# Embedding gather, two-layer pairwise field interaction, and a three-layer top tower

A Trainium2 kernel in raw Bass, and a series of changes to it. Each change is traced through the code, then its result is given.

The kernel handles 2048 samples in 8 rounds of two 128-sample tiles, each tile cut into 4 quarters. GpSimd gathers 39 embedding rows per sample; the vector and scalar engines transpose them and split them into three bf16 parts, which the tensor engine transposes and the scalar engine copies into `x_cols`. For each of the 8 uses of a quarter (seven chunks and one "left"), the tensor engine writes a selection into one of two alternating PSUM buffers `selected_ps`. The vector engine multiplies each chunk's selection by `left`, the tensor engine sums the products into `hidden_ps`, and the scalar engine evacuates PSUM and applies the ReLUs, while two more banks `aux_ps` carry transposes, Gram matrices and the top tower. All order between engines comes from explicit semaphore counts; the vector, scalar and tensor engines each derive most of the values from their own `Count` objects, and the rest come from the round and tile numbers or are constants.

## The inputs

The reference program's inputs, by name, type and shape:

~~~text
dense_ctx: float32 [2048, 16]
ids: int32 [2048, 39]
tbl_0: float32 [1000, 32]
tbl_1: float32 [12500, 32]
tbl_2: float32 [1250, 32]
tbl_3: float32 [1250, 32]
tbl_4: float32 [1000, 32]
tbl_5: float32 [12500, 32]
tbl_6: float32 [1250, 32]
tbl_7: float32 [125000, 32]
tbl_8: float32 [1000, 32]
tbl_9: float32 [1000, 32]
tbl_10: float32 [125000, 32]
tbl_11: float32 [12500, 32]
tbl_12: float32 [125000, 32]
tbl_13: float32 [1250, 32]
tbl_14: float32 [125000, 32]
tbl_15: float32 [1250, 32]
tbl_16: float32 [1000, 32]
tbl_17: float32 [125000, 32]
tbl_18: float32 [1000, 32]
tbl_19: float32 [12500, 32]
tbl_20: float32 [1000, 32]
tbl_21: float32 [1250, 32]
tbl_22: float32 [12500, 32]
tbl_23: float32 [1250, 32]
tbl_24: float32 [1250, 32]
tbl_25: float32 [1250, 32]
tbl_26: float32 [125000, 32]
tbl_27: float32 [1250, 32]
tbl_28: float32 [1250, 32]
tbl_29: float32 [125000, 32]
tbl_30: float32 [1000, 32]
tbl_31: float32 [1000, 32]
tbl_32: float32 [1250, 32]
tbl_33: float32 [12500, 32]
tbl_34: float32 [1250, 32]
tbl_35: float32 [1000, 32]
tbl_36: float32 [1000, 32]
tbl_37: float32 [1000, 32]
tbl_38: float32 [1000, 32]
W_top1: float32 [208, 512]
b_top1: float32 [512]
W_top2: float32 [512, 256]
b_top2: float32 [256]
W_top3: float32 [256, 1]
L0_rec_W1: float32 [1521, 128]
L0_rec_W2: float32 [2496, 128]
~~~

## The kernel

This version passes the check below.

~~~python
from contextlib import ExitStack
import concourse.bass as bass
from concourse import mybir
F32 = mybir.dt.float32
BF16 = mybir.dt.bfloat16
I32 = mybir.dt.int32
ALU = mybir.AluOpType
ACT = mybir.ActivationFunctionType
FIELDS = 39
DIM = 32
BATCH = 2048
TILE = 128
GROUPS = 4
BLOCKS = TILE // GROUPS
ROUNDS = BATCH // (2 * TILE)
QUARTERS = 4
QCOLS = TILE * DIM // QUARTERS
QBLOCKS = BLOCKS // QUARTERS
HALF = QCOLS // 2
HID = 64
FIN2 = 128
COPIES = 3
ROWS = COPIES * FIELDS
SHIFTS = (FIELDS + 1) // 2
CHUNKS = -(-SHIFTS // COPIES)
LAST_ROWS = (SHIFTS - COPIES * (CHUNKS - 1)) * FIELDS
HALF_F = (FIELDS + 1) // 2
PADDED = 2 * HALF_F
GCOLS = 2 * GROUPS * HALF_F
GRAM_BATCHES = (3, 3, 2)
RING = 4
TOP1, TOP2, CTX = 512, 256, 16
M1, M2 = TOP1 // 128, TOP2 // 128
PAIR = 2 * TILE
A_AT = 5
USES = CHUNKS + 1
AUX_ROUND = 2 * (QUARTERS + QUARTERS * (1 + len(GRAM_BATCHES))) + 6
AUX_END = 1 + len(GRAM_BATCHES) + 6
Y_COPY = 2 * (1 + len(GRAM_BATCHES)) + 6
Y_LAST = AUX_END - QUARTERS
class Count:
    def __init__(self, start, n=0):
        self.start, self.n = start, n
    def next(self):
        self.n += 1
        return self.n
    def value(self, n=None):
        return self.start + (self.n if n is None else n)
def aux_start(i):
    return i * AUX_ROUND - (AUX_END - QUARTERS)
def product_rows(chunk):
    return LAST_ROWS if chunk == CHUNKS - 1 else ROWS
def uses_of_quarter():
    return [*range(A_AT), "left", *range(A_AT, CHUNKS)]
def dlrm_tower(nc, dense_t, ids, tables, w1_pairs, w1_mirrored, w1_final, w2_pairs,
               w_top1, b_top1, w_top2, b_top2, w_top3, selection, ident_bf, ident_f, y):
    ctx = ExitStack()
    with ctx:
        def sb(name, shape, dt=F32):
            return ctx.enter_context(nc.sbuf_tensor(name, shape, dt))
        def pb(name, shape, dt=F32):
            return ctx.enter_context(nc.psum_tensor(name, shape, dt))
        def sem(name):
            return ctx.enter_context(nc.semaphore(name))
        w_pair = sb("w_pair", [ROWS, CHUNKS, HID])
        w_mirror = sb("w_mirror", [ROWS, CHUNKS, HID])
        w_final = sb("w_final", [128, HALF_F, HID])
        w_second = sb("w_second", [128, HALF_F, FIN2])
        wt1_z1 = sb("wt1_z1", [128, TOP1])
        wt1_z2 = sb("wt1_z2", [128, TOP1])
        wt1_ctx = sb("wt1_ctx", [CTX, TOP1])
        wt2 = sb("wt2", [128, M1, TOP2])
        wt3 = sb("wt3", [128, M2])
        bias1 = sb("bias1", [128, M1])
        bias2 = sb("bias2", [128, M2])
        select = sb("select", [ROWS, 1 + CHUNKS, 128], BF16)
        eye_bf = sb("eye_bf", [128, 128], BF16)
        eye_f = sb("eye_f", [128, 128])
        ids_sb = [sb(f"ids_sb{p}", [TILE, FIELDS], I32) for p in range(2)]
        x_rows = [sb(f"x_rows{p}", [TILE, FIELDS * DIM]) for p in range(2)]
        x_gd = [sb(f"x_gd{p}", [128, PADDED, BLOCKS]) for p in range(2)]
        x_rest = sb("x_rest", [128, BLOCKS, FIELDS])
        x_parts = sb("x_parts", [128, BLOCKS, COPIES, FIELDS], BF16)
        x_cols = [sb(f"x_cols{p}", [ROWS, QUARTERS, QCOLS], BF16) for p in range(2)]
        left = [sb(f"left{q}", [ROWS, QCOLS]) for q in range(2)]
        product = [sb(f"product{r}", [ROWS, QCOLS]) for r in range(RING)]
        hidden = [sb(f"hidden{q}", [128, HALF]) for q in range(2)]
        hx = sb("hx", [128, BLOCKS, 2 * HID])
        x_diag = sb("x_diag", [128, BLOCKS, 2, GROUPS, HALF_F])
        gram_h = sb("gram_h", [128, HALF_F, PAIR])
        gram_x = sb("gram_x", [128, HALF_F, PAIR])
        z1 = sb("z1", [128, PAIR])
        z2 = sb("z2", [128, PAIR])
        ctx_t = sb("ctx_t", [CTX, PAIR])
        top1 = sb("top1", [128, M1, PAIR])
        top2 = sb("top2", [128, M2, PAIR])
        y_sb = sb("y_sb", [1, PAIR])
        selected_ps = [pb(f"selected_ps{s}", [128, QCOLS]) for s in range(2)]
        hidden_ps = [pb(f"hidden_ps{q}", [128, HALF]) for q in range(2)]
        aux_ps = [pb(f"aux_ps{n}", [128, HALF]) for n in range(2)]
        gathers_begun = sem("gathers_begun")
        consts = sem("consts_loaded")
        ids_loaded = [sem(f"ids_loaded{p}") for p in range(2)]
        gathered = [sem(f"gathered{p}") for p in range(2)]
        ctx_loaded = sem("ctx_loaded")
        cleared = sem("buffers_cleared")
        weights_ready = sem("pair_weights_summed")
        x_turned = sem("x_turned")
        high_ready = sem("high_part_ready")
        rest_ready = sem("rest_ready")
        mid_ready = sem("mid_part_ready")
        parts_ready = sem("x_parts_ready")
        spread = sem("x_spread")
        selected = sem("selected")
        left_copied = sem("left_copied")
        products = sem("products_ready")
        summed = sem("products_summed")
        hidden_copied = sem("hidden_copied")
        aux_ready = sem("aux_ready")
        aux_copied = sem("aux_copied")
        y_free = sem("y_free")
        y_stored = sem("y_stored")
        CONSTS = [
            (w_pair[:], w1_pairs), (w_mirror[:], w1_mirrored), (select[:], selection),
            (eye_bf[:], ident_bf), (eye_f[:], ident_f), (w_final[:], w1_final), (w_second[:], w2_pairs),
            (wt1_z1[0:HID, :], w_top1[0:HID, :]), (wt1_z1[HID:2 * HID, :], w_top1[0:HID, :]),
            (wt1_z2[:], w_top1[HID:HID + FIN2, :]), (wt1_ctx[:], w_top1[HID + FIN2:, :]),
            (wt2[:], w_top2.rearrange("(m p) n -> p m n", p=128)),
            (wt3[:], w_top3), (bias1[:], b_top1), (bias2[:], b_top2),
        ]
        block = ctx.enter_context(nc.Block())
        @block.sync
        def _(sp):
            def load_ids(i, p):
                sp.dma_start(ids_sb[p][:], ids[bass.ds((2 * i + p) * TILE, TILE), :])\
                  .then_inc(ids_loaded[p], 16)
            def load_ctx(i):
                sp.dma_start(ctx_t[:], dense_t[:, bass.ds(i * PAIR, PAIR)]).then_inc(ctx_loaded, 16)
            def store_y(i):
                last = isinstance(i, int) and i == ROUNDS
                sp.wait_ge(aux_copied, aux_start(i) + (Y_LAST if last else Y_COPY))
                sp.dma_start(y[:, bass.ds((i - 1) * PAIR, PAIR)], y_sb[:]).then_inc(y_stored, 16)
                sp.wait_ge(y_stored, 16 * i)
                sp.sem_inc(y_free, 1)
            def round_(i):
                for p in range(2):
                    sp.wait_ge(gathered[p], 16 * FIELDS * i)
                    load_ids(i, p)
                store_y(i)
                load_ctx(i)
            for p in range(2):
                load_ids(0, p)
            for dst, src in CONSTS:
                sp.dma_start(dst, src).then_inc(consts, 16)
            load_ctx(0)
            with sp.Fori(1, ROUNDS) as i:
                round_(i)
            store_y(ROUNDS)
        @block.gpsimd
        def _(pool):
            def gather(i, p, first):
                if not first:
                    pool.wait_ge(x_turned, 2 * i + p - 1)
                pool.wait_ge(ids_loaded[p], 16 * (i + 1))
                pool.sem_inc(gathers_begun, 1)
                for f in range(FIELDS):
                    pool.indirect_dma_start(
                        out=x_rows[p][:, f * DIM:(f + 1) * DIM], out_offset=None,
                        in_=tables[f], in_offset=bass.IndirectOffsetOnAxis(ap=ids_sb[p][:, f:f + 1], axis=0),
                    ).then_inc(gathered[p], 16)
            for p in range(2):
                gather(0, p, True)
            with pool.Fori(1, ROUNDS) as i:
                for p in range(2):
                    gather(i, p, False)
        @block.vector
        def _(dve):
            def turn(i, p):
                dve.wait_ge(gathered[p], 16 * FIELDS * (i + 1))
                nc.vector.transpose(x_gd[p][:, 0:FIELDS, :].rearrange("p f l -> p (f l)"),
                                    x_rows[p][:]).then_inc(x_turned, 1)
            def rest(t, p):
                dve.wait_ge(high_ready, t + 1)
                nc.vector.tensor_tensor(x_rest[:], x_gd[p][:, 0:FIELDS, :].rearrange("p f l -> p l f"),
                                        x_parts[:, :, 0, :], ALU.subtract).then_inc(rest_ready, 1)
            def low(t):
                dve.wait_ge(mid_ready, t + 1)
                nc.vector.tensor_tensor(x_parts[:, :, 2, :], x_rest[:], x_parts[:, :, 1, :],
                                        ALU.subtract).then_inc(parts_ready, 1)
            def round_(i, first=False, last=False):
                sel = Count(2 * QUARTERS * USES * i + 1)
                prod = Count(2 * QUARTERS * CHUNKS * i)
                lefts = Count(2 * QUARTERS * i)
                for p in range(2):
                    more = not (last and p == 1)
                    i_next, p_next = (i, 1) if p == 0 else (i + 1, 0)
                    t_next = 2 * i + p + 1
                    for q in range(QUARTERS):
                        lefts.next()
                        for use in uses_of_quarter():
                            sel.next()
                            if use == "left":
                                continue
                            n = prod.next()
                            rows = product_rows(use)
                            if use == 0:
                                dve.wait_ge(left_copied, lefts.value())
                            skipped = int(not more and q == QUARTERS - 1 and use >= A_AT)
                            dve.wait_ge(selected, sel.value() - skipped)
                            if not first or n > RING:
                                dve.wait_ge(summed, prod.value() - RING)
                            nc.vector.tensor_tensor(
                                product[(n - 1) % RING][0:rows, :], left[q % 2][0:rows, :],
                                selected_ps[sel.n % 2][0:rows, :], ALU.mult).then_inc(products, 1)
                            if more and (q, use) == (0, CHUNKS - 1):
                                if not (first and p == 0):
                                    dve.wait_ge(spread, t_next - 1)
                                turn(i_next, p_next)
                            if more and (q, use) == (1, 3):
                                rest(t_next, p_next)
                            if more and (q, use) == (1, CHUNKS - 1):
                                low(t_next)
            for p in range(2):
                nc.vector.memset(x_gd[p][:, FIELDS:PADDED, :], 0.0).then_inc(cleared, 1)
            nc.vector.memset(hx[:, :, HID + FIELDS:2 * HID], 0.0).then_inc(cleared, 1)
            nc.vector.memset(x_diag[:].rearrange("p l a g f -> p (l a g f)"), 0.0).then_inc(cleared, 1)
            nc.vector.memset(y_sb[:], 0.0).then_inc(y_free, 1)
            dve.wait_ge(consts, 16 * len(CONSTS))
            nc.vector.tensor_tensor(w_pair[:], w_pair[:], w_mirror[:], ALU.add).then_inc(weights_ready, 1)
            turn(0, 0)
            rest(0, 0)
            low(0)
            round_(0, first=True)
            with dve.Fori(1, ROUNDS - 1) as i:
                round_(i)
            round_(ROUNDS - 1, last=True)
        @block.scalar
        def _(act):
            def copy(out, in_):
                return nc.scalar.activation(out, in_, ACT.Copy)
            def high(t, p):
                act.wait_ge(x_turned, t + 1)
                copy(x_parts[:, :, 0, :], x_gd[p][:, 0:FIELDS, :].rearrange("p f l -> p l f"))\
                    .then_inc(high_ready, 1)
            def mid(t):
                act.wait_ge(rest_ready, t + 1)
                copy(x_parts[:, :, 1, :], x_rest[:]).then_inc(mid_ready, 1)
            def spread_x(p):
                copy(hx[:, :, HID:HID + FIELDS], x_gd[p][:, 0:FIELDS, :].rearrange("p f l -> p l f"))
                for g in range(GROUPS):
                    rows = slice(DIM * g, DIM * (g + 1))
                    last = copy(x_diag[rows, :, :, g, :],
                                x_gd[p][rows, :, :].rearrange("p (f a) l -> p l a f", a=2))
                last.then_inc(spread, 1)
            def take_left(sel, q):
                act.wait_ge(selected, sel.value())
                copy(left[q % 2][:], selected_ps[sel.n % 2][0:ROWS, :]).then_inc(left_copied, 1)
            def take_hidden(n_summed, q):
                act.wait_ge(summed, n_summed)
                copy(hidden[q % 2][:], hidden_ps[q % 2][:]).then_inc(hidden_copied, 1)
            def aux(counts, work):
                n = counts.next()
                act.wait_ge(aux_ready, counts.value())
                work(aux_ps[(n - 1) % 2]).then_inc(aux_copied, 1)
            def x_turn(counts, p, q):
                aux(counts, lambda bank: copy(x_cols[p][:, q, :], bank[:].bitcast(BF16)[0:ROWS, :]))
            def hidden_turn(counts, q):
                out = hx[:, q * QBLOCKS:(q + 1) * QBLOCKS, 0:HID].rearrange("p (c m) k -> p m c k", c=2)
                aux(counts, lambda bank: copy(out, bank[:].rearrange("p (m c k) -> p m c k", c=2, k=HID)))
            def grams(counts, p, q, b):
                n = GRAM_BATCHES[b]
                l0 = q * QBLOCKS + sum(GRAM_BATCHES[:b])
                def work(bank):
                    view = bank[:, 0:n * GCOLS].rearrange("p (l a g f) -> p a l g f", a=2, g=GROUPS, f=HALF_F)
                    for to, rows in ((gram_h, 0), (gram_x, HID)):
                        cols = to[:, :, TILE * p:TILE * (p + 1)].rearrange("p f (g l) -> p l g f", g=GROUPS)
                        for a in range(2):
                            last = copy(cols[HID * a:HID * (a + 1), l0:l0 + n, :, :],
                                        view[rows:rows + HID, a, :, :, :])
                    return last
                aux(counts, work)
            def round_end(counts, step, i):
                def relu(out, bank, m0, bias, ms):
                    for k in range(ms):
                        last = nc.scalar.activation(out[:, m0 + k, :], bank[:, k * PAIR:(k + 1) * PAIR],
                                                    ACT.Relu, bias=bias[:, m0 + k:m0 + k + 1])
                    return last
                if step == "z":
                    aux(counts, lambda bank: copy(z2[:], bank[:, 0:PAIR]))
                    aux(counts, lambda bank: copy(z1[:], bank[:, 0:PAIR]))
                elif step == "top1":
                    aux(counts, lambda bank: relu(top1, bank, 0, bias1, 2))
                    aux(counts, lambda bank: relu(top1, bank, 2, bias1, 2))
                elif step == "top2":
                    aux(counts, lambda bank: relu(top2, bank, 0, bias2, 2))
                else:
                    act.wait_ge(y_free, i)
                    aux(counts, lambda bank: copy(y_sb[:], bank[0:1, 0:PAIR]))
            def quarter_end(counts, p, q):
                hidden_turn(counts, q)
                for b in range(len(GRAM_BATCHES)):
                    grams(counts, p, q, b)
            def round_(i, first=False, last=False):
                sel = Count(2 * QUARTERS * USES * i + 1)
                prod = Count(2 * QUARTERS * CHUNKS * i)
                aux_n = Count(QUARTERS if first else aux_start(i))
                for p in range(2):
                    more = not (last and p == 1)
                    i_next, p_next = (i, 1) if p == 0 else (i + 1, 0)
                    t = 2 * i + p
                    for q in range(QUARTERS):
                        before = (p, q - 1) if q else (1 - p, QUARTERS - 1)
                        has_before = not (first and (p, q) == (0, 0))
                        end_of_round = not first and (p, q) == (0, 1)
                        for pos, use in enumerate(uses_of_quarter()):
                            sel.next()
                            if pos == 0:
                                if has_before:
                                    take_hidden(prod.value(), before[1])
                                if q == 1:
                                    spread_x(p)
                                if end_of_round:
                                    round_end(aux_n, "z", i)
                            if pos == 1 and q >= 2 and more:
                                x_turn(aux_n, p_next, 2 * (q - 2))
                            if pos == 2 and q >= 2 and more:
                                x_turn(aux_n, p_next, 2 * (q - 2) + 1)
                            if pos == 2 and q == 1 and more:
                                high(t + 1, p_next)
                            if pos == 3:
                                if has_before:
                                    hidden_turn(aux_n, before[1])
                                if end_of_round:
                                    round_end(aux_n, "top1", i)
                            if pos == 4 and has_before:
                                grams(aux_n, *before, 0)
                            if use == "left" and (more or q < QUARTERS - 1):
                                take_left(sel, q + 1)
                            if pos == 6:
                                if has_before:
                                    grams(aux_n, *before, 1)
                                if end_of_round:
                                    round_end(aux_n, "top2", i)
                                if q == 1 and more:
                                    mid(t + 1)
                            if pos == 7:
                                if has_before:
                                    grams(aux_n, *before, 2)
                                if end_of_round:
                                    round_end(aux_n, "y", i)
                            if use != "left":
                                prod.next()
                return aux_n
            act.wait_ge(cleared, 4)
            act.wait_ge(consts, 16 * len(CONSTS))
            high(0, 0)
            mid(0)
            aux_n = Count(0)
            for q in range(QUARTERS):
                x_turn(aux_n, 0, q)
                if q == 0:
                    take_left(Count(1), 0)
            round_(0, first=True)
            with act.Fori(1, ROUNDS - 1) as i:
                round_(i)
            aux_n = round_(ROUNDS - 1, last=True)
            take_hidden(2 * QUARTERS * CHUNKS * ROUNDS, QUARTERS - 1)
            quarter_end(aux_n, 1, QUARTERS - 1)
            for step in ("z", "top1", "top2", "y"):
                round_end(aux_n, step, ROUNDS)
        @block.tensor
        def _(pe):
            def aux(counts, work, needs=None):
                n = counts.next()
                least = n - 2 if needs is None else max(n - 2, needs)
                if not isinstance(counts.start, int) or counts.start + least > 0:
                    pe.wait_ge(aux_copied, counts.value(least))
                work(aux_ps[(n - 1) % 2]).then_inc(aux_ready, 1)
                return n
            def x_turn(counts, t, p, q):
                if q == 0:
                    pe.wait_ge(parts_ready, t + 1)
                def work(bank):
                    for m in range(QBLOCKS):
                        last = nc.tensor.transpose(
                            bank[:].bitcast(BF16)[0:ROWS, m * 128:(m + 1) * 128],
                            x_parts[:, q * QBLOCKS + m, :, :].rearrange("p c f -> p (c f)"), eye_bf[:])
                    return last
                aux(counts, work)
            def hidden_turn(counts, n_copied, q):
                pe.wait_ge(hidden_copied, n_copied)
                def work(bank):
                    for m in range(HALF // 128):
                        cols = slice(m * 128, (m + 1) * 128)
                        last = nc.tensor.transpose(bank[:, cols], hidden[q % 2][:, cols], eye_f[:])
                    return last
                return aux(counts, work)
            def grams(counts, turned, n_spread, q, b):
                if b == 0:
                    pe.wait_ge(spread, n_spread)
                l0 = q * QBLOCKS + sum(GRAM_BATCHES[:b])
                def work(bank):
                    for m in range(GRAM_BATCHES[b]):
                        last = nc.tensor.matmul(
                            bank[:, m * GCOLS:(m + 1) * GCOLS], hx[:, l0 + m, :],
                            x_diag[:, l0 + m, :, :, :].rearrange("p a g f -> p (a g f)"),
                            start=True, stop=True)
                    return last
                return aux(counts, work, turned)
            def z_step(counts, needs):
                def second(bank):
                    for f in range(HALF_F):
                        last = nc.tensor.matmul(bank[:, 0:PAIR], w_second[:, f, :], gram_h[:, f, :],
                                                start=f == 0, stop=f == HALF_F - 1)
                    return last
                def first_(bank):
                    for f in range(HALF_F):
                        half = f % 2
                        last = nc.tensor.matmul(bank[HID * half:HID * (half + 1), 0:PAIR],
                                                w_final[:, f, :], gram_x[:, f, :],
                                                start=f < 2, stop=f >= HALF_F - 2)
                    return last
                aux(counts, second, needs)
                return aux(counts, first_, needs)
            def top1_step(counts, needs, i):
                pe.wait_ge(ctx_loaded, 16 * i)
                for h in range(2):
                    def work(bank):
                        for k in range(2):
                            cols = slice((2 * h + k) * 128, (2 * h + k + 1) * 128)
                            out = bank[:, k * PAIR:(k + 1) * PAIR]
                            nc.tensor.matmul(out, wt1_z1[:, cols], z1[:], start=True, stop=False)
                            nc.tensor.matmul(out, wt1_z2[:, cols], z2[:], start=False, stop=False)
                            last = nc.tensor.matmul(out, wt1_ctx[:, cols], ctx_t[:], start=False, stop=True)
                        return last
                    n = aux(counts, work, needs)
                return n
            def top2_step(counts, needs):
                def work(bank):
                    for k in range(M2):
                        out = bank[:, k * PAIR:(k + 1) * PAIR]
                        for m in range(M1):
                            last = nc.tensor.matmul(out, wt2[:, m, k * 128:(k + 1) * 128], top1[:, m, :],
                                                    start=m == 0, stop=m == M1 - 1)
                    return last
                return aux(counts, work, needs)
            def y_step(counts, needs):
                def work(bank):
                    for m in range(M2):
                        last = nc.tensor.matmul(bank[0:1, 0:PAIR], wt3[:, m:m + 1], top2[:, m, :],
                                                start=m == 0, stop=m == M2 - 1)
                    return last
                aux(counts, work, needs)
            def select_into(n_selected, what, p, q):
                chunk = 0 if what == "left" else 1 + what
                for h in range(2):
                    last = nc.tensor.matmul(selected_ps[n_selected % 2][:, h * HALF:(h + 1) * HALF],
                                            select[:, chunk, :], x_cols[p][:, q, h * HALF:(h + 1) * HALF],
                                            start=True, stop=True)
                last.then_inc(selected, 1)
            def sum_products(n, chunk, q):
                rows = product_rows(chunk)
                for c in range(2):
                    last = nc.tensor.matmul(hidden_ps[q % 2][HID * c:HID * (c + 1), :],
                                            w_pair[0:rows, chunk, :],
                                            product[(n - 1) % RING][0:rows, c * HALF:(c + 1) * HALF],
                                            start=chunk == 0, stop=chunk == CHUNKS - 1)
                last.then_inc(summed, 1)
            def round_(i, first=False, last=False):
                sel = Count(2 * QUARTERS * USES * i + 1)
                prod = Count(2 * QUARTERS * CHUNKS * i)
                lefts = Count(2 * QUARTERS * i + 1)
                hid = Count(2 * QUARTERS * i)
                aux_n = Count(QUARTERS if first else aux_start(i))
                order = [(p, q, use) for p in range(2) for q in range(QUARTERS) for use in uses_of_quarter()]
                order += [(2, 0, 0), (2, 0, 1)]
                for n_use, (p, q, use) in enumerate(order[:-2]):
                    pos = n_use % USES
                    more = not (last and p == 1)
                    t = 2 * i + p
                    before = (p, q - 1) if q else (1 - p, QUARTERS - 1)
                    has_before = not (first and (p, q) == (0, 0))
                    end_of_round = not first and (p, q) == (0, 1)
                    if use == "left":
                        lefts.next()
                        if more or q < QUARTERS - 1:
                            pe.wait_ge(left_copied, lefts.value())
                    else:
                        n = prod.next()
                        pe.wait_ge(products, prod.value())
                    p2, q2, use2 = order[n_use + 2]
                    if use2 == "left":
                        q2 += 1
                    p2, q2 = p2 + q2 // QUARTERS, q2 % QUARTERS
                    if not (last and p2 == 2):
                        if (q2, use2) in ((0, "left"), (1, "left"), (2, "left"), (3, "left")):
                            if q2 == 0:
                                pe.wait_ge(aux_copied, aux_n.value(x_turned_n))
                        select_into(sel.n + 2 + 1, use2, p2 % 2, q2)
                    sel.next()
                    if use != "left":
                        if use == 0 and (not first or p or q >= 2):
                            pe.wait_ge(hidden_copied, hid.value() - 1)
                        sum_products(n, use, q)
                    if pos == 0 and end_of_round:
                        z_n = z_step(aux_n, gram_n)
                    if pos in (0, 1) and q >= 2 and more:
                        x_turn(aux_n, t + 1, 1 - p, 2 * (q - 2) + pos)
                        x_turned_n = aux_n.n
                    if pos == 2:
                        if has_before:
                            turned_n = hidden_turn(aux_n, hid.value(), before[1])
                        if end_of_round:
                            top_n = top1_step(aux_n, z_n, i)
                    if has_before and pos in (4, 6, 7):
                        b = (4, 6, 7).index(pos)
                        n_spread = t + 1 if q else t
                        gram_n = grams(aux_n, turned_n, n_spread, before[1], b)
                    if end_of_round and pos == 6:
                        top_n = top2_step(aux_n, top_n)
                    if end_of_round and pos == 7:
                        y_step(aux_n, top_n)
                    if pos == USES - 1:
                        hid.next()
                return aux_n
            pe.wait_ge(consts, 16 * len(CONSTS))
            pe.wait_ge(cleared, 4)
            pe.wait_ge(weights_ready, 1)
            aux_n = Count(0)
            for q in range(QUARTERS):
                x_turn(aux_n, 0, 0, q)
                if q == 0:
                    pe.wait_ge(aux_copied, 1)
                    select_into(0, "left", 0, 0)
                    select_into(1, 0, 0, 0)
            pe.wait_ge(aux_copied, QUARTERS)
            pe.wait_ge(left_copied, 1)
            select_into(2, 1, 0, 0)
            round_(0, first=True)
            with pe.Fori(1, ROUNDS - 1) as i:
                round_(i)
            aux_n = round_(ROUNDS - 1, last=True)
            turned_n = hidden_turn(aux_n, 2 * QUARTERS * ROUNDS, QUARTERS - 1)
            for b in range(len(GRAM_BATCHES)):
                gram_n = grams(aux_n, turned_n, 2 * ROUNDS, QUARTERS - 1, b)
            z_n = z_step(aux_n, gram_n)
            top_n = top1_step(aux_n, z_n, ROUNDS)
            top_n = top2_step(aux_n, top_n)
            y_step(aux_n, top_n)
def build(nc, a, out):
    dlrm_tower(nc, a["dense_t"], a["ids"], [a[f"tbl_{f}"] for f in range(FIELDS)], a["w1_pairs"],
               a["w1_mirrored"], a["w1_final"], a["w2_pairs"], a["w_top1"], a["b_top1"], a["w_top2"],
               a["b_top2"], a["w_top3"], a["selection"], a["ident_bf"], a["ident_f"], out)
def lay_out(inputs):
    import numpy as np
    import ml_dtypes
    w1 = np.asarray(inputs["L0_rec_W1"]).reshape(FIELDS, FIELDS, 2 * HID)
    w2 = np.asarray(inputs["L0_rec_W2"]).reshape(FIELDS, HID, FIN2)
    i = np.arange(FIELDS)
    pairs = np.zeros((COPIES, FIELDS, CHUNKS, HID), np.float32)
    mirrored = np.zeros((COPIES, FIELDS, CHUNKS, HID), np.float32)
    selection = np.zeros((COPIES, FIELDS, 1 + CHUNKS, 128), np.float32)
    for a in range(COPIES):
        selection[:, i, 0, a * FIELDS + i] = 1.0
        for c in range(CHUNKS):
            shift = COPIES * c + a
            if shift >= SHIFTS:
                continue
            j = (i + shift) % FIELDS
            pairs[a, :, c] = w1[i, j, :HID]
            if shift:
                mirrored[a, :, c] = w1[j, i, :HID]
            selection[:, j, 1 + c, a * FIELDS + i] = 1.0
    final = np.zeros((HALF_F, 2, HID, HID), np.float32)
    second = np.zeros((HALF_F, 2, HID, FIN2), np.float32)
    for f in range(FIELDS):
        final[f // 2, f % 2, :FIELDS] = w1[:, f, HID:]
        second[f // 2, f % 2] = w2[f]
    arrays = {
        "dense_t": np.asarray(inputs["dense_ctx"]).T,
        "ids": np.asarray(inputs["ids"]),
        "w1_pairs": pairs.reshape(ROWS, CHUNKS, HID),
        "w1_mirrored": mirrored.reshape(ROWS, CHUNKS, HID),
        "w1_final": final.transpose(1, 2, 0, 3).reshape(128, HALF_F, HID),
        "w2_pairs": second.transpose(1, 2, 0, 3).reshape(128, HALF_F, FIN2),
        "w_top1": np.asarray(inputs["W_top1"]),
        "b_top1": np.asarray(inputs["b_top1"]).reshape(M1, 128).T,
        "w_top2": np.asarray(inputs["W_top2"]),
        "b_top2": np.asarray(inputs["b_top2"]).reshape(M2, 128).T,
        "w_top3": np.asarray(inputs["W_top3"]).reshape(M2, 128).T,
        "selection": selection.reshape(ROWS, 1 + CHUNKS, 128).astype(ml_dtypes.bfloat16),
        "ident_bf": np.eye(128, dtype=ml_dtypes.bfloat16),
        "ident_f": np.eye(128, dtype=np.float32),
    }
    for f in range(FIELDS):
        arrays[f"tbl_{f}"] = np.asarray(inputs[f"tbl_{f}"])
    return {k: np.ascontiguousarray(v) for k, v in arrays.items()}
def kernel(**inputs):
    import concourse.bacc as bacc
    from concourse.bass_utils import run_bass_kernel_spmd
    arrays = lay_out(inputs)
    nc = bacc.Bacc("TRN2", target_bir_lowering=False, num_devices=1)
    args = {}
    for name, v in arrays.items():
        args[name] = nc.dram_tensor(f"in_{name}", v.shape, mybir.dt.from_np(v.dtype), kind="ExternalInput").ap()
    out = nc.dram_tensor("y_out", (1, BATCH), F32, kind="ExternalOutput").ap()
    build(nc, args, out)
    r = run_bass_kernel_spmd(nc, [{f"in_{k}": v for k, v in arrays.items()}], core_ids=[0])
    return r.results[0]["y_out"].reshape(BATCH, 1)
~~~

## The check

Each version is built for the chip and then run in the instruction-level simulator with its race detector on. The run must end, and the outputs must be finite and agree with the reference within bounds. A version can fail by a data race (a PSUM bank conflict among them), a semaphore race, a deadlock, NaN or inf, wrong values, a read of memory that it has not written, or a refusal by the build. The simulator fills memory that was never written with NaN and refuses most reads of bytes that still belong to an earlier tile.

## Change 1, to the kernel above

~~~diff
--- before.py
+++ after.py
@@ -53,7 +53,7 @@
 def uses_of_quarter():
     return [*range(A_AT), "left", *range(A_AT, CHUNKS)]
 def dlrm_tower(nc, dense_t, ids, tables, w1_pairs, w1_mirrored, w1_final, w2_pairs,
-               w_top1, b_top1, w_top2, b_top2, w_top3, selection, ident_bf, ident_f, y):
+               w_top1, b_top1, w_top2, b_top2, w_top3, selection, ident, y):
     ctx = ExitStack()
     with ctx:
         def sb(name, shape, dt=F32):
@@ -100,6 +100,7 @@
         aux_ps = [pb(f"aux_ps{n}", [128, HALF]) for n in range(2)]
         gathers_begun = sem("gathers_begun")
         consts = sem("consts_loaded")
+        casts = sem("casts_loaded")
         ids_loaded = [sem(f"ids_loaded{p}") for p in range(2)]
         gathered = [sem(f"gathered{p}") for p in range(2)]
         ctx_loaded = sem("ctx_loaded")
@@ -121,13 +122,13 @@
         y_free = sem("y_free")
         y_stored = sem("y_stored")
         CONSTS = [
-            (w_pair[:], w1_pairs), (w_mirror[:], w1_mirrored), (select[:], selection),
-            (eye_bf[:], ident_bf), (eye_f[:], ident_f), (w_final[:], w1_final), (w_second[:], w2_pairs),
+            (w_pair[:], w1_pairs), (w_mirror[:], w1_mirrored), (eye_f[:], ident), (w_final[:], w1_final), (w_second[:], w2_pairs),
             (wt1_z1[0:HID, :], w_top1[0:HID, :]), (wt1_z1[HID:2 * HID, :], w_top1[0:HID, :]),
             (wt1_z2[:], w_top1[HID:HID + FIN2, :]), (wt1_ctx[:], w_top1[HID + FIN2:, :]),
             (wt2[:], w_top2.rearrange("(m p) n -> p m n", p=128)),
             (wt3[:], w_top3), (bias1[:], b_top1), (bias2[:], b_top2),
         ]
+        CASTS = [(select[:], selection), (eye_bf[:], ident)]
         block = ctx.enter_context(nc.Block())
         @block.sync
         def _(sp):
@@ -168,6 +169,8 @@
                         out=x_rows[p][:, f * DIM:(f + 1) * DIM], out_offset=None,
                         in_=tables[f], in_offset=bass.IndirectOffsetOnAxis(ap=ids_sb[p][:, f:f + 1], axis=0),
                     ).then_inc(gathered[p], 16)
+            for dst, src in CASTS:
+                pool.dma_start(dst, src).then_inc(casts, 16)
             for p in range(2):
                 gather(0, p, True)
             with pool.Fori(1, ROUNDS) as i:
@@ -550,10 +553,9 @@
 def build(nc, a, out):
     dlrm_tower(nc, a["dense_t"], a["ids"], [a[f"tbl_{f}"] for f in range(FIELDS)], a["w1_pairs"],
                a["w1_mirrored"], a["w1_final"], a["w2_pairs"], a["w_top1"], a["b_top1"], a["w_top2"],
-               a["b_top2"], a["w_top3"], a["selection"], a["ident_bf"], a["ident_f"], out)
+               a["b_top2"], a["w_top3"], a["selection"], a["ident"], out)
 def lay_out(inputs):
     import numpy as np
-    import ml_dtypes
     w1 = np.asarray(inputs["L0_rec_W1"]).reshape(FIELDS, FIELDS, 2 * HID)
     w2 = np.asarray(inputs["L0_rec_W2"]).reshape(FIELDS, HID, FIN2)
     i = np.arange(FIELDS)
@@ -588,9 +590,8 @@
         "w_top2": np.asarray(inputs["W_top2"]),
         "b_top2": np.asarray(inputs["b_top2"]).reshape(M2, 128).T,
         "w_top3": np.asarray(inputs["W_top3"]).reshape(M2, 128).T,
-        "selection": selection.reshape(ROWS, 1 + CHUNKS, 128).astype(ml_dtypes.bfloat16),
-        "ident_bf": np.eye(128, dtype=ml_dtypes.bfloat16),
-        "ident_f": np.eye(128, dtype=np.float32),
+        "selection": selection.reshape(ROWS, 1 + CHUNKS, 128),
+        "ident": np.eye(128, dtype=np.float32),
     }
     for f in range(FIELDS):
         arrays[f"tbl_{f}"] = np.asarray(inputs[f"tbl_{f}"])
~~~

`select` and `eye_bf` are now filled from fp32 sources by DMAs on the GpSimd queue, counted on a new semaphore `casts`, and leave the `CONSTS` list. Two things are to be checked: whether every tensor-engine read of `select` and `eye_bf` is ordered after the `CASTS` transfers land, and whether each wait on `consts` still matches the loads that increment it.

The tensor engine first reads `eye_bf` in the opening `x_turn` and `select` in the `select_into` calls behind it, all after `pe.wait_ge(parts_ready, t + 1)`. `low(0)` raises that semaphore, after `mid`, `rest`, `high` and `turn(0, 0)`, and `turn` waits for `gathered[0]` at 16 * 39 = 624, the full count of the first 39 gathers. `gather(1, 0)` waits for `x_turned`, so no later gather can fill this count.

No line waits on `casts`, but both `CASTS` transfers precede those gathers on the GpSimd queue. The Trainium skill's page "DMA: Bandwidth & Descriptors" says that all 16 engines post the increment of a software-generated DMA, and that an engine's increment lands only after every earlier write from that engine. At 624 each engine's `CASTS` writes have therefore landed.

`CONSTS` drops from 15 entries to 13. The sync loop makes one increment of 16 per entry, and the vector, scalar and tensor waits all use `16 * len(CONSTS)`, now 208. The cast sources hold only 0 and 1, which are exact in bf16.

Verdict: it passes the check.

Result: the version passed the check.

## Change 2, to the kernel above

~~~diff
--- before.py
+++ after.py
@@ -359,7 +359,7 @@
             for q in range(QUARTERS):
                 x_turn(aux_n, 0, q)
                 if q == 0:
-                    take_left(Count(1), 0)
+                    take_left(Count(0, 1), 0)
             round_(0, first=True)
             with act.Fori(1, ROUNDS - 1) as i:
                 round_(i)
~~~

The scalar engine's opening `take_left` receives `Count(0, 1)` in place of `Count(1)`, which keeps the awaited value at 1 and changes `sel.n` from 0 to 1. Two things are to be checked: whether `selected_ps[sel.n % 2]` is the buffer that holds the first "left" selection, and whether a `selected` count of 1 orders that copy against the tensor engine's writes to the same buffer.

`select_into(0, "left", 0, 0)` writes `selected_ps[0 % 2]`, so the first left selection is in `selected_ps[0]`. `Count(0, 1)` has `start` 0 and `n` 1. In `take_left` its `value()` is 0 + 1 = 1, and `selected_ps[sel.n % 2]` is `selected_ps[1]`. The copy into `left[0]` therefore takes its rows from the buffer meant for use 0, not from the one that holds the left selection.

On the tensor engine the left call raises `selected` to 1 with its second matmul. The next line, `select_into(1, 0, 0, 0)`, has no wait in front of it; it writes both halves of `selected_ps[1]` and only then raises `selected` to 2. The scalar engine is released at 1, after the left selection and possibly before the second call has signalled anything.

So the scalar read of `selected_ps1` and the tensor write of `selected_ps1` use the same PSUM banks with no semaphore between them. The first wait of the tensor engine on `left_copied` comes after both calls, so it does not hold that write back either.

Verdict: it fails with a data race.

Result: the version failed with a data race.

~~~text
PsumBankConflict: PSUM bank conflict (core 0): Activation READ(selected_ps1) and the earlier PE WRITE(selected_ps1) both use PSUM bank 2, partitions 0-31, and nothing orders them: the earlier instruction is PE instruction #11 and engine Activation is only synchronized with PE instructions through #10. Two engines may not access one 2048-byte PSUM bank within the same 32-partition quadrant at the same time, reads included and whether or not their bytes overlap (here partitions 0-127 on PE and 0-116 on Activation): the bank is one single-ported RAM per partition and the hardware does not arbitrate. On trn2 the NEFF runs to completion and NRT reports TRAINIUM_NC_ERROR_TYPE_PSUM_COLLISION (NRT_EXEC_COMPLETED_WITH_ERR, code 1004), a colliding read can return corrupted data and a colliding Activation or DVE write is mostly dropped; measured for every pairing of a PE write, an Activation read or write and a DVE read or write in one block, clean across quadrants and across banks. Order the two with a semaphore wait, or put them on different banks. (neuron-cc's scheduler fences such pairs, in a pass concourse does not run; Tile serializes the accesses to each PSUM bank.)
[cut]
~~~

## Change 3, to the kernel above

~~~diff
--- before.py
+++ after.py
@@ -205,8 +205,7 @@
                             rows = product_rows(use)
                             if use == 0:
                                 dve.wait_ge(left_copied, lefts.value())
-                            skipped = int(not more and q == QUARTERS - 1 and use >= A_AT)
-                            dve.wait_ge(selected, sel.value() - skipped)
+                            dve.wait_ge(selected, sel.value())
                             if not first or n > RING:
                                 dve.wait_ge(summed, prod.value() - RING)
                             nc.vector.tensor_tensor(
@@ -359,7 +358,7 @@
             for q in range(QUARTERS):
                 x_turn(aux_n, 0, q)
                 if q == 0:
-                    take_left(Count(1), 0)
+                    take_left(Count(0, 1), 0)
             round_(0, first=True)
             with act.Fori(1, ROUNDS - 1) as i:
                 round_(i)
@@ -531,11 +530,11 @@
                 x_turn(aux_n, 0, 0, q)
                 if q == 0:
                     pe.wait_ge(aux_copied, 1)
-                    select_into(0, "left", 0, 0)
-                    select_into(1, 0, 0, 0)
+                    select_into(1, "left", 0, 0)
+                    select_into(2, 0, 0, 0)
             pe.wait_ge(aux_copied, QUARTERS)
             pe.wait_ge(left_copied, 1)
-            select_into(2, 1, 0, 0)
+            select_into(3, 1, 0, 0)
             round_(0, first=True)
             with pe.Fori(1, ROUNDS - 1) as i:
                 round_(i)
~~~

The opening `select_into` calls are renumbered from 1, the first `take_left` gets `Count(0, 1)`, and the vector engine's `selected` wait loses its `skipped` correction. Two things are to be checked: whether `selected` reaches every value the vector engine awaits in the last quarter, and whether `take_left` and the first products read the `selected_ps` buffers that the opening calls fill.

The opening issues 3 selections, seven rounds issue 64 each, and the last round issues 61, because `if not (last and p2 == 2)` drops three. The total is 3 + 448 + 61 = 512. In the last round `sel.start` is 449, so in its last quarter, without `skipped`, use 5 awaits 512 and use 6, at `sel.n` 64, awaits 513. That value never comes, so the final product would park forever. This lies at the end of the run.

At the start, `take_left(Count(0, 1), 0)` waits for 1 and reads `selected_ps[1]`, which `select_into(1, "left", 0, 0)` filled; these two agree. Use 0 is written by `select_into(2, 0, 0, 0)` into `selected_ps[0]`. The first product, with `sel.n` 1, instead reads `selected_ps[1]`, once `left_copied` is 1 and `selected` is 2.

`select_into(3, 1, 0, 0)` also writes `selected_ps[1]`. It waits for `aux_copied` at 4 and `left_copied` at 1, and for no `products` count. Once the left copy is done, the vector read and the tensor write of `selected_ps1` are unordered. This is met in the first quarter, long before the missing count.

Verdict: it fails with a data race.

Result: the version failed with a data race.

~~~text
PsumBankConflict: PSUM bank conflict (core 0): PE WRITE(selected_ps1) and the earlier DVE READ(selected_ps1) both use PSUM bank 2, partitions 0-31, and nothing orders them: the earlier instruction is DVE instruction #10 and engine PE is only synchronized with DVE instructions through #9. Two engines may not access one 2048-byte PSUM bank within the same 32-partition quadrant at the same time, reads included and whether or not their bytes overlap (here partitions 0-116 on DVE and 0-127 on PE): the bank is one single-ported RAM per partition and the hardware does not arbitrate. On trn2 the NEFF runs to completion and NRT reports TRAINIUM_NC_ERROR_TYPE_PSUM_COLLISION (NRT_EXEC_COMPLETED_WITH_ERR, code 1004), a colliding read can return corrupted data and a colliding Activation or DVE write is mostly dropped; measured for every pairing of a PE write, an Activation read or write and a DVE read or write in one block, clean across quadrants and across banks. Order the two with a semaphore wait, or put them on different banks. (neuron-cc's scheduler fences such pairs, in a pass concourse does not run; Tile serializes the accesses to each PSUM bank.)
[cut]
~~~

## Change 4, to the kernel above

~~~diff
--- before.py
+++ after.py
@@ -332,18 +332,18 @@
                                     hidden_turn(aux_n, before[1])
                                 if end_of_round:
                                     round_end(aux_n, "top1", i)
+                            if pos == 4 and (more or q < QUARTERS - 1):
+                                take_left(sel, q + 1)
                             if pos == 4 and has_before:
                                 grams(aux_n, *before, 0)
-                            if use == "left" and (more or q < QUARTERS - 1):
-                                take_left(sel, q + 1)
                             if pos == 6:
                                 if has_before:
                                     grams(aux_n, *before, 1)
                                 if end_of_round:
                                     round_end(aux_n, "top2", i)
-                                if q == 1 and more:
+                            if pos == 7:
+                                if q == 0 and more:
                                     mid(t + 1)
-                            if pos == 7:
                                 if has_before:
                                     grams(aux_n, *before, 2)
                                 if end_of_round:
~~~

The scalar engine's `take_left` moves from the "left" use to position 4, ahead of the first `grams`, and `mid` moves from quarter 1, position 6 to quarter 0, position 7. Two things are to be checked: whether `take_left` with `sel` at position 4 awaits and reads the "left" selection, and whether `rest_ready` can reach the count `mid` awaits before the scalar engine issues `high`.

In quarter 0 of round 0, `sel.n` is 5 at position 4 and the left selection is number 6, one position later. `take_left(sel, q + 1)` now waits for `selected` at 6 and reads `selected_ps[1]`. That is the selection of use 4; the left one belongs to `selected_ps[0]` at count 7. The vector engine's fifth product has the same `sel.n`, waits for the same 6, and reads `selected_ps[1]` too. Between the scalar read and this vector read stands no semaphore: the product waits further only for `summed` at 1. The Trainium skill's page "PSUM — Partial Sum Buffer" counts two engines' reads of one bank and quadrant as a collision, so this is a race, and `left[1]` also gets the wrong rows.

`mid(1)` at quarter 0, position 7 waits for `rest_ready` at 2. `rest(1)` waits for `high_ready` at 2, and `high(1)` stands in the scalar queue at quarter 1, position 2, behind `mid(1)`. That circle never opens, but it starts at position 7, after the colliding reads at position 4.

Verdict: it fails with a data race.

Result: the version failed with a data race.

~~~text
PsumBankConflict: PSUM bank conflict (core 0): DVE READ(selected_ps1) and the earlier Activation READ(selected_ps1) both use PSUM bank 2, partitions 0-31, and nothing orders them: the earlier instruction is Activation instruction #8 and engine DVE is only synchronized with Activation instructions through #7. Two engines may not access one 2048-byte PSUM bank within the same 32-partition quadrant at the same time, reads included and whether or not their bytes overlap (here partitions 0-116 on Activation and 0-116 on DVE): the bank is one single-ported RAM per partition and the hardware does not arbitrate. On trn2 the NEFF runs to completion and NRT reports TRAINIUM_NC_ERROR_TYPE_PSUM_COLLISION (NRT_EXEC_COMPLETED_WITH_ERR, code 1004), a colliding read can return corrupted data and a colliding Activation or DVE write is mostly dropped; measured for every pairing of a PE write, an Activation read or write and a DVE read or write in one block, clean across quadrants and across banks. Order the two with a semaphore wait, or put them on different banks. (neuron-cc's scheduler fences such pairs, in a pass concourse does not run; Tile serializes the accesses to each PSUM bank.)
[cut]
~~~

## Change 5, on top of change 1

~~~diff
--- before.py
+++ after.py
@@ -34,6 +34,7 @@
 PAIR = 2 * TILE
 A_AT = 5
 USES = CHUNKS + 1
+SPREAD_AT = {False: {0: (0, 1), 1: (2,), 2: (3,), 3: (4,)}, True: {0: (0, 1, 2, 3, 4)}}
 AUX_ROUND = 2 * (QUARTERS + QUARTERS * (1 + len(GRAM_BATCHES))) + 6
 AUX_END = 1 + len(GRAM_BATCHES) + 6
 Y_COPY = 2 * (1 + len(GRAM_BATCHES)) + 6
@@ -215,13 +216,13 @@
                             nc.vector.tensor_tensor(
                                 product[(n - 1) % RING][0:rows, :], left[q % 2][0:rows, :],
                                 selected_ps[sel.n % 2][0:rows, :], ALU.mult).then_inc(products, 1)
-                            if more and (q, use) == (0, CHUNKS - 1):
+                            if more and (q, use) == (0, 0):
                                 if not (first and p == 0):
                                     dve.wait_ge(spread, t_next - 1)
                                 turn(i_next, p_next)
-                            if more and (q, use) == (1, 3):
+                            if more and (q, use) == (0, 4):
                                 rest(t_next, p_next)
-                            if more and (q, use) == (1, CHUNKS - 1):
+                            if more and (q, use) == (1, 1):
                                 low(t_next)
             for p in range(2):
                 nc.vector.memset(x_gd[p][:, FIELDS:PADDED, :], 0.0).then_inc(cleared, 1)
@@ -248,16 +249,18 @@
             def mid(t):
                 act.wait_ge(rest_ready, t + 1)
                 copy(x_parts[:, :, 1, :], x_rest[:]).then_inc(mid_ready, 1)
-            def spread_x(p):
-                copy(hx[:, :, HID:HID + FIELDS], x_gd[p][:, 0:FIELDS, :].rearrange("p f l -> p l f"))
-                for g in range(GROUPS):
-                    rows = slice(DIM * g, DIM * (g + 1))
-                    last = copy(x_diag[rows, :, :, g, :],
-                                x_gd[p][rows, :, :].rearrange("p (f a) l -> p l a f", a=2))
-                last.then_inc(spread, 1)
-            def take_left(sel, q):
-                act.wait_ge(selected, sel.value())
-                copy(left[q % 2][:], selected_ps[sel.n % 2][0:ROWS, :]).then_inc(left_copied, 1)
+            def spread_x(p, part):
+                if part == 0:
+                    copy(hx[:, :, HID:HID + FIELDS], x_gd[p][:, 0:FIELDS, :].rearrange("p f l -> p l f"))
+                    return
+                rows = slice(DIM * (part - 1), DIM * part)
+                last = copy(x_diag[rows, :, :, part - 1, :],
+                            x_gd[p][rows, :, :].rearrange("p (f a) l -> p l a f", a=2))
+                if part == GROUPS:
+                    last.then_inc(spread, 1)
+            def take_left(sel, q, ahead=1):
+                act.wait_ge(selected, sel.value(sel.n + ahead))
+                copy(left[q % 2][:], selected_ps[(sel.n + ahead) % 2][0:ROWS, :]).then_inc(left_copied, 1)
             def take_hidden(n_summed, q):
                 act.wait_ge(summed, n_summed)
                 copy(hidden[q % 2][:], hidden_ps[q % 2][:]).then_inc(hidden_copied, 1)
@@ -320,15 +323,16 @@
                             if pos == 0:
                                 if has_before:
                                     take_hidden(prod.value(), before[1])
-                                if q == 1:
-                                    spread_x(p)
-                                if end_of_round:
-                                    round_end(aux_n, "z", i)
+                            if q == 1:
+                                for part in SPREAD_AT[end_of_round].get(pos, ()):
+                                    spread_x(p, part)
+                            if pos == 0 and end_of_round:
+                                round_end(aux_n, "z", i)
                             if pos == 1 and q >= 2 and more:
                                 x_turn(aux_n, p_next, 2 * (q - 2))
                             if pos == 2 and q >= 2 and more:
                                 x_turn(aux_n, p_next, 2 * (q - 2) + 1)
-                            if pos == 2 and q == 1 and more:
+                            if pos == 2 and q == 0 and more:
                                 high(t + 1, p_next)
                             if pos == 3:
                                 if has_before:
@@ -362,7 +366,7 @@
             for q in range(QUARTERS):
                 x_turn(aux_n, 0, q)
                 if q == 0:
-                    take_left(Count(1), 0)
+                    take_left(Count(1), 0, ahead=0)
             round_(0, first=True)
             with act.Fori(1, ROUNDS - 1) as i:
                 round_(i)
@@ -527,6 +531,7 @@
                         hid.next()
                 return aux_n
             pe.wait_ge(consts, 16 * len(CONSTS))
+            pe.wait_ge(casts, 16 * len(CASTS))
             pe.wait_ge(cleared, 4)
             pe.wait_ge(weights_ready, 1)
             aux_n = Count(0)
~~~

The vector engine's `turn`, `rest` and `low` and the scalar engine's `high` move earlier, `spread_x` is split into parts, `take_left` gains `ahead`, and the tensor engine waits on `casts`. Two things are to be checked: whether `take_left(sel, q + 1)` with the default `ahead` reads the "left" selection, and whether `mid` can signal `mid_ready` without needing products issued after `low`.

The call `take_left(sel, q + 1)` still stands at `use == "left"`, where `sel.n` is already the number of the left selection: 6 in quarter 0, in `selected_ps[0]`. With `ahead=1` it awaits `sel.value(7)`, which is 8, and reads `selected_ps[7 % 2]`, the selection of use 5. The sixth product also has `sel.n` 7: it waits for `selected` at 8 and `summed` at 2, then reads `selected_ps[1]`. Nothing orders these scalar and vector reads. The Trainium skill's page "PSUM — Partial Sum Buffer" counts two engines' reads of one bank and quadrant as a collision; `left[1]` also receives use 5's rows.

`low(1)` now parks the vector engine after product 9, at quarter 1, use 1, until `mid_ready` is 2. `mid(1)` is still at quarter 1, position 6, behind `hidden_turn` at position 3, which waits for `aux_ready` at 5. The tensor engine issues that turn only after `products` reaches 10, and product 10 stands behind `low(1)`. This circle is a second fault, but it lies in quarter 1, after the collision in quarter 0.

Verdict: it fails with a data race.

Result: the version failed with a data race.

~~~text
PsumBankConflict: PSUM bank conflict (core 0): DVE READ(selected_ps1) and the earlier Activation READ(selected_ps1) both use PSUM bank 2, partitions 0-31, and nothing orders them: the earlier instruction is Activation instruction #9 and engine DVE is only synchronized with Activation instructions through #8. Two engines may not access one 2048-byte PSUM bank within the same 32-partition quadrant at the same time, reads included and whether or not their bytes overlap (here partitions 0-116 on Activation and 0-116 on DVE): the bank is one single-ported RAM per partition and the hardware does not arbitrate. On trn2 the NEFF runs to completion and NRT reports TRAINIUM_NC_ERROR_TYPE_PSUM_COLLISION (NRT_EXEC_COMPLETED_WITH_ERR, code 1004), a colliding read can return corrupted data and a colliding Activation or DVE write is mostly dropped; measured for every pairing of a PE write, an Activation read or write and a DVE read or write in one block, clean across quadrants and across banks. Order the two with a semaphore wait, or put them on different banks. (neuron-cc's scheduler fences such pairs, in a pass concourse does not run; Tile serializes the accesses to each PSUM bank.)
[cut]
~~~
